# Decoder layer with selective scan, cross-attention, feed-forward and routed experts

A Trainium2 kernel in Tile, and a series of changes to it. Each change is traced through the code, then its result is given.

The first part walks 8 batches of 16 state steps: ScalarE makes the decays, GpSimd the products, VectorE the scans, and TensorE sums the outputs into two `acc` banks. Three kinds of generator are woven between the steps: `head` prepares the next batch, `rest` runs attention, feed-forward and routing for the previous one, and `scatter` writes a batch's pair numbers into `tab_d`, each advanced to its next `yield` mostly by `go`. All their matmul results pass through the two `ps` slots of `ps_front`, and `tc.manual_schedule` keeps the code's order on TensorE, ScalarE, VectorE and GpSimd. The second part sorts the routed pairs into expert blocks, fetches weights and tokens over eight lanes, runs the blocks, and stores their rows in `y_d`. A last loop gathers eight rows per token, adds the shared expert and the residual from `x3_d`, and normalizes.

## The inputs

The reference program's inputs, by name, type and shape:

~~~text
x: float32 [8, 256, 256]
ctx_1024: float32 [8, 256, 256]
L0_attn_diff: float32 [4, 256, 256]
L0_attn_h_in_proj_w: float32 [1024, 256]
L0_attn_h_conv_w: float32 [512, 4]
L0_attn_h_conv_b: float32 [512]
L0_attn_h_x_proj_w: float32 [48, 512]
L0_attn_h_dt_proj_w: float32 [512, 16]
L0_attn_h_dt_proj_b: float32 [512]
L0_attn_h_A_log: float32 [512, 16]
L0_attn_h_D_param: float32 [512]
L0_attn_h_out_proj_w: float32 [256, 512]
L0_attn_d_in_proj_w: float32 [1024, 256]
L0_attn_d_conv_w: float32 [512, 4]
L0_attn_d_conv_b: float32 [512]
L0_attn_d_x_proj_w: float32 [48, 512]
L0_attn_d_dt_proj_w: float32 [512, 16]
L0_attn_d_dt_proj_b: float32 [512]
L0_attn_d_A_log: float32 [512, 16]
L0_attn_d_D_param: float32 [512]
L0_attn_d_out_proj_w: float32 [256, 512]
L0_xattn_Wq: float32 [256, 256]
L0_xattn_bq: float32 [256]
L0_xattn_Wk: float32 [256, 256]
L0_xattn_bk: float32 [256]
L0_xattn_Wv: float32 [256, 256]
L0_xattn_bv: float32 [256]
L0_xattn_Wo: float32 [256, 256]
L0_xattn_bo: float32 [256]
L0_xattn_W1: float32 [256, 1024]
L0_xattn_b1: float32 [1024]
L0_xattn_W2: float32 [1024, 256]
L0_xattn_b2: float32 [256]
L0_xattn_ln1_g: float32 [256]
L0_xattn_ln1_b: float32 [256]
L0_xattn_ln2_g: float32 [256]
L0_xattn_ln2_b: float32 [256]
L0_ffn_router_w: float32 [160, 256]
L0_ffn_expert_bias: float32 [160]
L0_ffn_w_gate: float32 [160, 128, 256]
L0_ffn_w_down: float32 [160, 256, 128]
L0_ffn_w_gate_shared: float32 [128, 256]
L0_ffn_w_down_shared: float32 [256, 128]
~~~

## The kernel

This version passes the check below.

~~~python
from contextlib import ExitStack
import concourse.bass as bass
import concourse.tile as tile
from concourse import mybir
from concourse.bass_types import dram_disjoint_views
from concourse.masks import make_identity
from concourse._compat import with_exitstack
F32 = mybir.dt.float32
AF = mybir.ActivationFunctionType
ALU = mybir.AluOpType
AX = mybir.AxisListType
P = 128
B, S, D = 8, 256, 256
KD = D // P
TT = S // P
DI = 512
KI = DI // P
NS = 16
RK = 16
NTAP = 4
FF = 1024
KF = FF // P
NE = 160
TOPK = 8
ROUTED_SCALE = 2.5
EPS = 1e-5
NG = 4
LEAD = 3
NT = 512
T = B * S
NTT = T // P
NBLK = T * TOPK // P + NE
QB = -(-NBLK // P)
LANES = 8
USUAL = T * TOPK // P + NE // 2 + LANES
PER = T // P
BIG = float(1 << 20)
C_CONVW = 0
C_CONVB = C_CONVW + KI * NTAP
C_DTB = C_CONVB + KI
C_D = C_DTB + KI
C_ALOG = C_D + KI
C_BQ = C_ALOG + KI * NS
C_BK = C_BQ + KD
C_B1 = C_BK + KD
C_G1 = C_B1 + KF
C_H1 = C_G1 + KD
C_END = C_H1 + KD
R_BV, R_BO, R_B2, R_G1, R_H1, R_G2, R_H2 = (i * D for i in range(7))
R_EB = 7 * D
R_END = R_EB + NE
@with_exitstack
def decoder_layer(
    ctx: ExitStack,
    tc: tile.TileContext,
    x: bass.AP,
    x_t: bass.AP,
    cx: bass.AP,
    cx_t: bass.AP,
    in_w: bass.AP,
    xp_w: bass.AP,
    dt_w: bass.AP,
    out_w: bass.AP,
    attn_w: bass.AP,
    w1: bass.AP,
    w2: bass.AP,
    router: bass.AP,
    cols: bass.AP,
    rows: bass.AP,
    experts: bass.AP,
    shared: bass.AP,
    out: bass.AP,
):
    nc = tc.nc
    PSUM = bass.MemoryType.PSUM
    keep = ctx.enter_context(tc.tile_pool(name="keep", bufs=1))
    pools = {}
    small = ctx.enter_context(tc.tile_pool(name="small", bufs=4))
    dram = ctx.enter_context(tc.tile_pool(name="dram", bufs=1, space=bass.MemoryType.DRAM))
    ident = keep.tile([P, P], F32, name="ident")
    make_identity(nc, ident)
    eps = keep.tile([P, 1], F32, name="eps")
    nc.vector.memset(eps, EPS)
    x3_t = keep.tile([P, KD, B * S], F32, name="x3_t")
    x3_d = dram.tile([T, D], F32, name="x3_d")
    y_d = dram.tile([NBLK * P, D], F32, name="y_d")
    tab_d = dram.tile([NE * T, 1], F32, name="tab_d")
    tab_views = dram_disjoint_views(tab_d, NTT * TOPK)
    wts_all = keep.tile([P, NTT, TOPK], F32, name="wts_all")
    which_all = keep.tile([P, NTT, TOPK], F32, name="which_all")
    place_all = keep.tile([P, NTT, TOPK], F32, name="place_all")
    first_place = keep.tile([P, NE], F32, name="first_place")
    nc.gpsimd.iota(first_place, pattern=[[T, NE]], base=0, channel_multiplier=0, allow_small_or_imprecise_dtypes=True)
    so_far = keep.tile([P, NE], F32, name="so_far")
    nc.gpsimd.iota(so_far, pattern=[[T // P, NE]], base=0, channel_multiplier=0, allow_small_or_imprecise_dtypes=True)
    tiny = keep.tile([P, 1], F32, name="tiny")
    nc.vector.memset(tiny, 1e-9)
    expert_no = keep.tile([P, NE], F32, name="expert_no")
    nc.gpsimd.iota(expert_no, pattern=[[1, NE]], base=0, channel_multiplier=0, allow_small_or_imprecise_dtypes=True)
    pair_no = keep.tile([P, NTT, TOPK], F32, name="pair_no")
    nc.gpsimd.iota(
        pair_no, pattern=[[P * TOPK, NTT], [1, TOPK]], base=0, channel_multiplier=TOPK,
        allow_small_or_imprecise_dtypes=True,
    )
    ones = keep.tile([P, P], F32, name="ones")
    nc.vector.memset(ones, 1.0)
    before_me = keep.tile([P, P], F32, name="before_me")
    nc.gpsimd.affine_select(
        out=before_me, in_=ones, pattern=[[1, P]], compare_op=ALU.is_gt, fill=0.0, base=0, channel_multiplier=-1
    )
    def bank(name):
        return pools["ps"].tile([P, NT], F32, tag="ps", name=name)
    def exps():
        return nc.scalar.preload_act_table_set("natural_log_exp_and_others")
    def scaling(src, name):
        st = small.tile([P, TT, 6], F32, tag="st", name=f"st_{name}")
        mv = small.tile([P, TT, 2], F32, tag="mv", name=f"mv_{name}")
        rs = small.tile([P, TT], F32, tag="rs", name=f"rs_{name}")
        nm = small.tile([P, TT], F32, tag="nm", name=f"nm_{name}")
        nb = small.tile([P, TT], F32, tag="nb", name=f"nb_{name}")
        for c in range(TT):
            nc.vector.bn_stats(st[:, c, :], src[:, c, :])
        for c in range(TT):
            nc.vector.bn_aggr(mv[:, c, :], st[:, c, :])
        nc.scalar.activation(rs, mv[:, :, 1], AF.Ln, bias=eps)
        nc.scalar.activation(rs, rs, AF.Exp, scale=-0.5)
        nc.scalar.activation(nm, mv[:, :, 0], AF.Identity, scale=-1.0)
        for c in range(TT):
            nc.scalar.activation(nb[:, c : c + 1], nm[:, c : c + 1], AF.Identity, scale=rs[:, c : c + 1])
        return rs, nb
    def layernorm(dst, src, name):
        rs, nb = scaling(src, name)
        for c in range(TT):
            nc.scalar.activation(
                dst[:, c, :], src[:, c, :], AF.Identity, bias=nb[:, c : c + 1], scale=rs[:, c : c + 1]
            )
    def turned(src, name):
        pt = bank(f"pt_{name}").rearrange("p (k t) -> p k t", k=KD)
        for k in range(KD):
            for c in range(TT):
                nc.tensor.transpose(pt[:, k, c * P : (c + 1) * P], src[:, c, k * P : (k + 1) * P], ident)
        return pt
    def mid(row, n):
        return row[:, None, :].to_broadcast([P, n, row.shape[-1]])
    with ExitStack() as first:
        wts = first.enter_context(tc.tile_pool(name="wts", bufs=1))
        m1 = first.enter_context(tc.tile_pool(name="m1", bufs=1))
        m2 = first.enter_context(tc.tile_pool(name="m2", bufs=2))
        m3 = first.enter_context(tc.tile_pool(name="m3", bufs=3))
        m4 = first.enter_context(tc.tile_pool(name="m4", bufs=4))
        pools["ps"] = first.enter_context(tc.tile_pool(name="ps_front", bufs=2, space=PSUM))
        acc = first.enter_context(tc.tile_pool(name="acc_front", bufs=2, space=PSUM))
        held = first.enter_context(tc.tile_pool(name="held", bufs=1, space=PSUM))
        a1 = first.enter_context(tc.tile_pool(name="a1", bufs=1))
        a2 = first.enter_context(tc.tile_pool(name="a2", bufs=2))
        dr = first.enter_context(tc.tile_pool(name="dr", bufs=2, space=bass.MemoryType.DRAM))
        def weight(src, k, n, name):
            t = wts.tile([P, k, n], F32, name=name)
            nc.sync.dma_start(t, src.rearrange("(k p) n -> p k n", p=P))
            return t
        def load_x(b):
            xt = m2.tile([P, KD, S], F32, tag="xt", name=f"xt_{b}")
            nc.sync.dma_start(xt, x_t[:, b, :].rearrange("(k p) t -> p k t", p=P))
            return xt
        cv = wts.tile([P, C_END], F32, name="cv")
        nc.sync.dma_start(cv, cols)
        xt0 = load_x(0)
        in_sb = weight(in_w, KD, 2 * DI, "in_sb")
        xp_sb = weight(xp_w, KI, RK + 2 * NS, "xp_sb")
        dt_sb = wts.tile([RK, DI], F32, name="dt_sb")
        nc.sync.dma_start(dt_sb, dt_w)
        out_sb = weight(out_w, KI, D, "out_sb")
        rv = wts.tile([P, R_END], F32, name="rv")
        nc.sync.dma_start(rv, rows.partition_broadcast(P))
        wq, wk, wv, wo = (weight(attn_w[i], KD, D, f"attn_w{i}") for i in range(4))
        w1_sb = weight(w1, KD, FF, "w1_sb")
        w2_sb = weight(w2, KF, D, "w2_sb")
        rt_sb = weight(router, KD, NE, "rt_sb")
        none = wts.tile([P, D], F32, name="none")
        nc.gpsimd.memset(none, BIG)
        def fill():
            w = none.shape[-1]
            v = tab_d.rearrange("(i p n) o -> p i (n o)", p=P, n=w // 2)
            nc.sync.dma_start(v, none[:, None, : w // 2].to_broadcast([P, NE * T * 2 // (P * w), w // 2]))
            nc.sync.dma_start(
                y_d[USUAL * P :, :].rearrange("(p a n) d -> p a (n d)", p=P, n=w // D),
                none[:, None, :].to_broadcast([P, (NBLK - USUAL) * D // w, w]),
            )
        na = wts.tile([P, KI * NS], F32, name="na")
        exps()
        nc.scalar.activation(na, cv[:, C_ALOG : C_ALOG + KI * NS], AF.Exp)
        nc.vector.tensor_scalar_mul(na, na, -1.0)
        hb = rv[:, R_H1 : R_H1 + D]
        diag = wts.tile([P, KI, P], F32, name="diag")
        for k in range(KI):
            nc.vector.tensor_scalar_mul(diag[:, k, :], ident, cv[:, C_D + k : C_D + k + 1])
        decay = [held.tile([P, 2, S], F32, name=f"decay{j}") for j in range(KI // 2)]
        for t in decay:
            nc.vector.memset(t[:, :, 0:1], 0.0)
        states = held.tile([P, KI, S], F32, name="states")
        states_f = states.rearrange("p k t -> p (k t)")
        def head(b, xt, made):
            u = m1.tile([P, KI, S], F32, tag="u", name=f"u_{b}")
            sz = m2.tile([P, KI, S], F32, tag="sz", name=f"sz_{b}")
            def projected(j):
                pj = bank(f"pj_{b}_{j}").rearrange("p (e t) -> p e t", e=2)
                for e in range(2):
                    o = (2 * j + e) * P
                    for k in range(KD):
                        nc.tensor.matmul(
                            pj[:, e, :], in_sb[:, k, o : o + P], xt[:, k, :], start=(k == 0), stop=(k == KD - 1)
                        )
                return pj
            for j in range(KI // 2):
                pj = projected(j)
                yield
                for e in range(2):
                    k = 2 * j + e
                    nc.scalar.activation(
                        u[:, k, :], pj[:, e, :], AF.Identity, bias=cv[:, C_CONVB + k : C_CONVB + k + 1],
                        scale=cv[:, C_CONVW + (k + 1) * NTAP - 1 : C_CONVW + (k + 1) * NTAP],
                    )
                yield
                for e in range(2):
                    k = 2 * j + e
                    for i in range(NTAP - 1):
                        late = NTAP - 1 - i
                        nc.vector.scalar_tensor_tensor(
                            u[:, k, late:], pj[:, e, : S - late],
                            cv[:, C_CONVW + k * NTAP + i : C_CONVW + k * NTAP + i + 1], u[:, k, late:], ALU.mult, ALU.add,
                        )
                    if e == 0:
                        yield
            for j in range(KI // 2):
                pz = projected(KI // 2 + j)
                yield
                nc.scalar.copy(sz[:, 2 * j : 2 * j + 2, :], pz)
            nc.scalar.activation(u, u, AF.Silu)
            nc.scalar.activation(sz, sz, AF.Silu)
            exps()
            px = bank(f"px_{b}")
            for k in range(KI):
                nc.tensor.matmul(px[: RK + 2 * NS, :S], xp_sb[:, k, :], u[:, k, :], start=(k == 0), stop=(k == KI - 1))
            yield
            xd = m2.tile([RK + 2 * NS, S], F32, tag="xd", name=f"xd_{b}")
            nc.scalar.copy(xd, px[: RK + 2 * NS, :S])
            bc_d = dr.tile([2, NS, S], F32, tag="bc_d", name=f"bc_d_{b}")
            nc.sync.dma_start(bc_d.rearrange("a n t -> (a n) t"), xd[RK:, :])
            made["bc_d"] = bc_d
            v = m1.tile([P, KI, S], F32, tag="v", name=f"v_{b}")
            e = m1.tile([P, KI, S], F32, tag="e", name=f"e_{b}")
            delta = m2.tile([P, KI, S], F32, tag="delta", name=f"delta_{b}")
            for j in range(KI // 2):
                pd = bank(f"pd_{b}_{j}").rearrange("p (e t) -> p e t", e=2)
                for i in range(2):
                    k = 2 * j + i
                    nc.tensor.matmul(pd[:, i, :], dt_sb[:, k * P : (k + 1) * P], xd[:RK, :], start=True, stop=True)
                yield
                for i in range(2):
                    k = 2 * j + i
                    nc.scalar.activation(
                        v[:, k, :], pd[:, i, :], AF.Identity, bias=cv[:, C_DTB + k : C_DTB + k + 1]
                    )
            nc.scalar.activation(e, v, AF.Abs)
            yield
            nc.scalar.activation(e, e, AF.Exp, scale=-1.0)
            nc.scalar.activation(delta, e, AF.Identity, bias=ones[:, 0:1])
            yield
            nc.vector.scalar_tensor_tensor(e, delta, 1.0, e, ALU.subtract, ALU.subtract)
            nc.scalar.preload_act_table_set("natural_log")
            nc.scalar.activation(delta, delta, AF.Ln)
            exps()
            nc.gpsimd.tensor_sub(delta, delta, e)
            yield
            yield
            nc.vector.scalar_tensor_tensor(delta, v, 0.0, delta, ALU.max, ALU.add)
            du = m2.tile([P, KI, S], F32, tag="du", name=f"du_{b}")
            nc.gpsimd.tensor_mul(du, delta, u)
            made.update(u=u, sz=sz, delta=delta, du=du)
        def bc_load(b, i, n, bc_d):
            t = m2.tile([P, NG, S], F32, tag=f"bc{i}", name=f"bc{i}_{b}_{n}")
            nc.sync.dma_start(t, bc_d[i, n : n + NG, :].partition_broadcast(P))
            return t
        def product(b, n, made):
            if n % NG == 0:
                made["b_rows"] = bc_load(b, 0, n, made["bc_d"])
            g = m4.tile([P, KI, S], F32, tag="g", name=f"g_{b}_{n}")
            nc.gpsimd.tensor_mul(g, made["du"], mid(made["b_rows"][:, n % NG, :], KI))
            made[n] = g.rearrange("p k t -> p (k t)")
        def decays(b, n, made):
            for k in range(KI):
                nc.scalar.activation(
                    decay[k // 2][:, k % 2, 1:], made["delta"][:, k, 1:], AF.Exp,
                    scale=na[:, k * NS + n : k * NS + n + 1],
                )
        def scans(b, n, made):
            gf = made.pop(n)
            for j in range(KI // 2):
                part = slice(j * NT, (j + 1) * NT)
                nc.vector.tensor_tensor_scan(
                    states_f[:, part], decay[j].rearrange("p k t -> p (k t)"), gf[:, part], 0.0, ALU.mult, ALU.add
                )
        def output(b, n, made):
            if n % NG == 0:
                made["c_rows"] = bc_load(b, 1, n, made["bc_d"])
            h = m3.tile([P, KI, S], F32, tag="h", name=f"h_{b}_{n}")
            hf = h.rearrange("p k t -> p (k t)")
            nc.vector.tensor_mul(h, states, mid(made["c_rows"][:, n % NG, :], KI))
            if n == 0:
                made["ya"] = [acc.tile([P, NT], F32, tag="acc", name=f"ya_{b}_{j}") for j in range(KI // 2)]
            ya, u = made["ya"], made["u"]
            for j in range(KI // 2):
                nc.tensor.matmul(ya[j], ident, hf[:, j * NT : (j + 1) * NT], start=(n == 0), stop=(n == NS - 1))
            if n == 0:
                for k in range(KI):
                    nc.tensor.matmul(
                        ya[k // 2][:, (k % 2) * S : (k % 2 + 1) * S], diag[:, k, :], u[:, k, :],
                        start=False, stop=False,
                    )
        def rest(b, sz, ya):
            xn = a2.tile([P, TT, D], F32, tag="xn", name=f"xn_{b}")
            nc.sync.dma_start(xn, x[b].rearrange("(c p) d -> p c d", p=P))
            ct = a2.tile([P, KD, S], F32, tag="ct", name=f"ct_{b}")
            nc.sync.dma_start(ct, cx_t[:, b, :].rearrange("(k p) t -> p k t", p=P))
            cn = a2.tile([P, TT, D], F32, tag="cn", name=f"cn_{b}")
            nc.sync.dma_start(cn, cx[b].rearrange("(c p) d -> p c d", p=P))
            for j in range(KI // 2):
                g = sz[:, 2 * j : 2 * j + 2, :].rearrange("p k t -> p (k t)")
                nc.vector.tensor_mul(g, g, ya[j])
            yield
            po = bank(f"po_{b}").rearrange("p (c d) -> p c d", c=TT)
            for c in range(TT):
                for k in range(KI):
                    nc.tensor.matmul(
                        po[:, c, :], sz[:, k, c * P : (c + 1) * P], out_sb[:, k, :],
                        start=(k == 0), stop=(k == KI - 1),
                    )
            yield
            def projected(w, src, name):
                pp = bank(f"p{name}_{b}").rearrange("p (m t) -> p m t", m=KD)
                for m in range(KD):
                    for k in range(KD):
                        nc.tensor.matmul(
                            pp[:, m, :], w[:, k, m * P : (m + 1) * P], src[:, k, :], start=(k == 0), stop=(k == KD - 1)
                        )
                return pp
            def biased(pp, bias, name):
                dst = a1.tile([P, KD, S], F32, tag=name, name=f"{name}_{b}")
                for m in range(KD):
                    nc.scalar.activation(dst[:, m, :], pp[:, m, :], AF.Identity, bias=cv[:, bias + m : bias + m + 1])
                return dst
            pk = projected(wk, ct, "kt")
            yield
            nc.vector.tensor_add(xn, xn, po)
            kt = biased(pk, C_BK, "kt")
            x1 = a2.tile([P, TT, D], F32, tag="x1", name=f"x1_{b}")
            layernorm(x1, xn, f"x1_{b}")
            yield
            val = a1.tile([P, TT, D], F32, tag="val", name=f"val_{b}")
            pv = bank(f"pv_{b}").rearrange("p (c d) -> p c d", c=TT)
            for c in range(TT):
                for k in range(KD):
                    nc.tensor.matmul(
                        pv[:, c, :], ct[:, k, c * P : (c + 1) * P], wv[:, k, :], start=(k == 0), stop=(k == KD - 1)
                    )
            yield
            nc.vector.tensor_add(val, pv, mid(rv[:, R_BV : R_BV + D], TT))
            pt = turned(x1, f"x1_{b}")
            yield
            x1t = a1.tile([P, KD, S], F32, tag="x1t", name=f"x1t_{b}")
            nc.scalar.copy(x1t, pt)
            pq = projected(wq, x1t, "qt")
            yield
            qt = biased(pq, C_BQ, "qt")
            x2 = a1.tile([P, TT, D], F32, tag="x2", name=f"x2_{b}")
            nc.vector.scalar_tensor_tensor(x2, cn, 2.0, x1, ALU.mult, ALU.add)
            nc.gpsimd.tensor_add(x2, x2, mid(rv[:, R_BO : R_BO + D], TT))
            nc.gpsimd.tensor_add(x1, x1, mid(rv[:, R_H2 : R_H2 + D], TT))
            psc = bank(f"psc_{b}").rearrange("p (c t) -> p c t", c=TT)
            for c in range(TT):
                for k in range(KD):
                    nc.tensor.matmul(
                        psc[:, c, :], qt[:, k, c * P : (c + 1) * P], kt[:, k, :], start=(k == 0), stop=(k == KD - 1)
                    )
            yield
            yield
            scale = 1.0 / 16.0
            top = small.tile([P, TT], F32, tag="top", name=f"top_{b}")
            nc.vector.tensor_reduce(top, psc, AX.X, ALU.max)
            nc.scalar.activation(top, top, AF.Identity, scale=-scale)
            total = small.tile([P, TT], F32, tag="total", name=f"total_{b}")
            prob = a1.tile([P, TT, S], F32, tag="prob", name=f"prob_{b}")
            for c in range(TT):
                nc.scalar.activation(
                    prob[:, c, :], psc[:, c, :], AF.Exp, bias=top[:, c : c + 1], scale=scale,
                    accum_out=total[:, c : c + 1],
                )
            yield
            nc.vector.reciprocal(total, total)
            pt = turned(prob, f"prob_{b}")
            yield
            prob_t = a1.tile([P, TT, S], F32, tag="prob_t", name=f"prob_t_{b}")
            nc.scalar.copy(prob_t, pt)
            pat = bank(f"pat_{b}").rearrange("p (m t) -> p m t", m=KD)
            for m in range(KD):
                for c in range(TT):
                    nc.tensor.matmul(
                        pat[:, m, :], val[:, c, m * P : (m + 1) * P], prob_t[:, c, :],
                        start=(c == 0), stop=(c == TT - 1),
                    )
            yield
            at = a1.tile([P, KD, S], F32, tag="x1t", name=f"at_{b}")
            nc.scalar.copy(at, pat)
            pm = bank(f"pm_{b}").rearrange("p (c d) -> p c d", c=TT)
            for c in range(TT):
                for k in range(KD):
                    nc.tensor.matmul(
                        pm[:, c, :], at[:, k, c * P : (c + 1) * P], wo[:, k, :], start=(k == 0), stop=(k == KD - 1)
                    )
            yield
            yield
            for c in range(TT):
                nc.vector.scalar_tensor_tensor(
                    x2[:, c, :], pm[:, c, :], total[:, c : c + 1], x2[:, c, :], ALU.mult, ALU.add
                )
            layernorm(x2, x2, f"x2_{b}")
            yield
            yield
            pt = turned(x2, f"x2_{b}")
            yield
            x2t = a1.tile([P, KD, S], F32, tag="x2t", name=f"x2t_{b}")
            for k in range(KD):
                nc.scalar.activation(
                    x2t[:, k, :], pt[:, k, :], AF.Identity, bias=cv[:, C_H1 + k : C_H1 + k + 1],
                    scale=cv[:, C_G1 + k : C_G1 + k + 1],
                )
            nc.gpsimd.tensor_mul(x2, x2, mid(rv[:, R_G1 : R_G1 + D], TT))
            nc.gpsimd.tensor_add(x2, x2, mid(hb, TT))
            ht = a1.tile([P, KF, S], F32, tag="ht", name=f"ht_{b}")
            for j in range(KF // 2):
                ph = bank(f"ph_{b}_{j}").rearrange("p (e t) -> p e t", e=2)
                for i in range(2):
                    f = 2 * j + i
                    for k in range(KD):
                        nc.tensor.matmul(
                            ph[:, i, :], w1_sb[:, k, f * P : (f + 1) * P], x2t[:, k, :],
                            start=(k == 0), stop=(k == KD - 1),
                        )
                yield
                for i in range(2):
                    f = 2 * j + i
                    nc.scalar.activation(ht[:, f, :], ph[:, i, :], AF.Relu, bias=cv[:, C_B1 + f : C_B1 + f + 1])
            pf = bank(f"pf_{b}").rearrange("p (c d) -> p c d", c=TT)
            for c in range(TT):
                for f in range(KF):
                    nc.tensor.matmul(
                        pf[:, c, :], ht[:, f, c * P : (c + 1) * P], w2_sb[:, f, :], start=(f == 0), stop=(f == KF - 1)
                    )
                yield
            yield
            nc.vector.tensor_add(x2, x2, pf)
            layernorm(x2, x2, f"ff_{b}")
            yield
            nc.gpsimd.tensor_mul(x2, x2, mid(rv[:, R_G2 : R_G2 + D], TT))
            nc.gpsimd.tensor_add(x2, x2, x1)
            yield
            yield
            x3 = a1.tile([P, TT, D], F32, tag="x2t", name=f"x3_{b}")
            layernorm(x3, x2, f"x3_{b}")
            nc.sync.dma_start(x3_d[b * S : (b + 1) * S, :].rearrange("(c p) d -> p c d", p=P), x3)
            yield
            yield
            pt = turned(x3, f"x3_{b}")
            yield
            xt = x3_t[:, :, b * S : (b + 1) * S]
            nc.scalar.copy(xt, pt)
            pl = bank(f"pl_{b}")[:, : TT * NE].rearrange("p (c e) -> p c e", c=TT)
            for c in range(TT):
                for k in range(KD):
                    nc.tensor.matmul(
                        pl[:, c, :], xt[:, k, c * P : (c + 1) * P], rt_sb[:, k, :], start=(k == 0), stop=(k == KD - 1)
                    )
            yield
            pr = a1.tile([P, TT, NE], F32, tag="pr", name=f"pr_{b}")
            nc.vector.tensor_add(pr, pl, mid(rv[:, R_EB : R_EB + NE], TT))
            nc.scalar.activation(pr, pr, AF.Sigmoid)
            exps()
            yield
            yield
            chosen = a1.tile([P, TT, NE], F32, tag="chosen", name=f"chosen_{b}")
            best = small.tile([P, TT, TOPK], F32, tag="best", name=f"best_{b}")
            which = small.tile([P, TT, TOPK], mybir.dt.uint32, tag="which", name=f"which_{b}")
            whichf = small.tile([P, TT, TOPK], F32, tag="whichf", name=f"whichf_{b}")
            den = small.tile([P, TT], F32, tag="den", name=f"den_{b}")
            for c in range(TT):
                nc.vector.max(best[:, c, :], pr[:, c, :])
                nc.vector.match_replace(chosen[:, c, :], best[:, c, :], pr[:, c, :], -1.0)
            nc.scalar.activation(chosen, chosen, AF.Relu, scale=-1.0)
            for c in range(TT):
                nc.vector.max_index(which[:, c, :], best[:, c, :], pr[:, c, :])
            nc.gpsimd.tensor_copy(whichf, which)
            nc.vector.tensor_reduce(den, best, AX.X, ALU.add)
            nc.scalar.activation(den, den, AF.Identity, bias=tiny)
            yield
            pn = bank(f"pn_{b}")
            for c in range(TT):
                at = pn[:, c * NE : (c + 1) * NE]
                nc.tensor.matmul(at, before_me, chosen[:, c, :], start=True, stop=False)
                nc.tensor.matmul(at, ones, so_far, start=False, stop=True)
                nc.gpsimd.tensor_add(so_far, so_far, chosen[:, c, :])
            nc.vector.reciprocal(den, den)
            yield
            yield
            place = place_all[:, b * TT : (b + 1) * TT, :]
            placei = small.tile([P, TT, TOPK], mybir.dt.int32, tag="placei", name=f"placei_{b}")
            expert = small.tile([P, TT, TOPK], mybir.dt.int32, tag="expert", name=f"expert_{b}")
            for c in range(TT):
                at = pn[:, c * NE : (c + 1) * NE]
                key = a1.tile([P, NE], F32, tag="key", name=f"key_{b}_{c}")
                nc.vector.scalar_tensor_tensor(key, at, 1.0, chosen[:, c, :], ALU.add, ALU.mult)
                nc.vector.max(place[:, c, :], key)
            nc.vector.tensor_scalar_add(place, place, -1.0)
            nc.vector.tensor_copy(placei, place)
            nc.vector.tensor_single_scalar(expert, placei, T.bit_length() - 1, op=ALU.logical_shift_right)
            ordered = which_all[:, b * TT : (b + 1) * TT, :]
            nc.vector.tensor_copy(ordered, expert)
            scattered.append(scatter(b, placei))
            yield
            for c in range(TT):
                i = b * TT + c
                match = a1.tile([P, TOPK, TOPK], F32, tag="match", name=f"match_{b}_{c}")
                nc.vector.tensor_tensor(
                    match, ordered[:, c, :, None].to_broadcast([P, TOPK, TOPK]),
                    whichf[:, c, None, :].to_broadcast([P, TOPK, TOPK]), ALU.is_equal,
                )
                nc.vector.tensor_mul(match, match, best[:, c, None, :].to_broadcast([P, TOPK, TOPK]))
                nc.vector.tensor_reduce(wts_all[:, i, :], match, AX.X, ALU.add)
                nc.vector.tensor_scalar(
                    wts_all[:, i, :], wts_all[:, i, :], den[:, c : c + 1], ROUTED_SCALE, ALU.mult, ALU.mult
                )
        def scatter(b, placei):
            for c in range(TT):
                for j in range(TOPK):
                    i = b * TT + c
                    nc.gpsimd.indirect_dma_start(
                        out=tab_views[i * TOPK + j], out_offset=bass.IndirectOffsetOnAxis(ap=placei[:, c, j : j + 1], axis=0),
                        in_=pair_no[:, i, j : j + 1], in_offset=None,
                    )
                    if j % 2:
                        yield
        def go(stages):
            while stages:
                try:
                    return next(stages[0])
                except StopIteration:
                    stages.pop(0)
        rows_made = [{} for _ in range(B)]
        heads, rests, scattered = [], [], []
        E_ = mybir.EngineType
        with tc.manual_schedule(engines={E_.PE, E_.Activation, E_.DVE, E_.Pool}):
            for _ in head(0, xt0, rows_made[0]):
                pass
            nc.gpsimd.tensor_add(hb, hb, rv[:, R_B2 : R_B2 + D])
            steps = [(b, n) for b in range(B) for n in range(NS)]
            ahead = 0
            for i, (b, n) in enumerate(steps):
                made = rows_made[b]
                if n == 0:
                    if b + 1 < B:
                        heads.append(head(b + 1, load_x(b + 1), rows_made[b + 1]))
                    if b == 0:
                        product(0, 0, made)
                        ahead = 1
                        decays(0, 0, made)
                        fill()
                if n == NS - 2:
                    while heads:
                        go(heads)
                scans(b, n, made)
                while ahead < min(i + LEAD + 1, len(steps)) and "du" in rows_made[steps[ahead][0]]:
                    product(*steps[ahead], rows_made[steps[ahead][0]])
                    ahead += 1
                if i + 1 < len(steps):
                    decays(*steps[i + 1], rows_made[steps[i + 1][0]])
                if n == 0 and b > 0:
                    before = rows_made[b - 1]
                    rests.append(rest(b - 1, before["sz"], before["ya"]))
                    next(rests[-1])
                else:
                    go(rests)
                if n % 2 == 0:
                    go(heads)
                output(b, n, made)
                go(rests)
                go(heads)
                go(scattered)
                if len(rests) > 1:
                    go(rests)
            rests.append(rest(B - 1, made["sz"], made["ya"]))
            while rests:
                go(rests)
            while scattered:
                go(scattered)
    I32 = mybir.dt.int32
    blk = ctx.enter_context(tc.tile_pool(name="blk", bufs=1))
    pools["ps"] = ctx.enter_context(tc.tile_pool(name="ps", bufs=4, space=PSUM))
    acc = ctx.enter_context(tc.tile_pool(name="acc", bufs=4, space=PSUM))
    b2 = ctx.enter_context(tc.tile_pool(name="b2", bufs=2))
    b3 = ctx.enter_context(tc.tile_pool(name="b3", bufs=3))
    b4 = ctx.enter_context(tc.tile_pool(name="b4", bufs=4))
    sh = blk.tile([P, KD * P + D], F32, name="sh")
    nc.sync.dma_start(sh, shared)
    nblk = blk.tile([P, NE], F32, name="nblk")
    nblki = blk.tile([P, NE], I32, name="nblki")
    upto = blk.tile([P, NE], F32, name="upto")
    total = bank("total")[:, :NE]
    nc.tensor.matmul(total, ones, so_far, start=True, stop=True)
    nc.vector.tensor_sub(nblk, total, first_place)
    nc.vector.tensor_scalar_add(nblk, nblk, float(P - 1))
    nc.vector.tensor_copy(nblki, nblk)
    nc.vector.tensor_single_scalar(nblki, nblki, 7, op=ALU.logical_shift_right)
    nc.vector.tensor_copy(nblk, nblki)
    nc.vector.tensor_tensor_scan(upto, ones[:, 0:1].to_broadcast([P, NE]), nblk, 0.0, ALU.mult, ALU.add)
    moved = blk.tile([P, NE], F32, name="moved")
    nc.vector.tensor_sub(moved, upto, nblk)
    nc.vector.scalar_tensor_tensor(moved, moved, float(P), first_place, ALU.mult, ALU.subtract)
    slot = blk.tile([P, NTT, TOPK], F32, name="slot")
    sloti = blk.tile([P, NTT, TOPK], I32, name="sloti")
    turn = blk.tile([P, QB], I32, name="turn")
    nc.gpsimd.iota(turn, pattern=[[P, QB]], base=0, channel_multiplier=1)
    lanei = blk.tile([P, QB], I32, name="lanei")
    nc.vector.tensor_single_scalar(lanei, turn, LANES - 1, op=ALU.bitwise_and)
    nc.vector.tensor_single_scalar(turn, turn, LANES.bit_length() - 1, op=ALU.logical_shift_right)
    step = blk.tile([P, QB], F32, name="step")
    nc.vector.tensor_copy(step, turn)
    block_no = blk.tile([P, QB], F32, name="block_no")
    nc.vector.tensor_copy(block_no, lanei)
    leni = blk.tile([P, 1], I32, name="leni")
    lane_len = blk.tile([P, 1], F32, name="lane_len")
    nc.vector.tensor_scalar_add(lane_len, upto[:, NE - 1 : NE], float(LANES - 1))
    nc.vector.tensor_copy(leni, lane_len)
    nc.vector.tensor_single_scalar(leni, leni, LANES.bit_length() - 1, op=ALU.logical_shift_right)
    nc.vector.tensor_copy(lane_len, leni)
    lane_ends = blk.tile([P, LANES], F32, name="lane_ends")
    for i in range(LANES):
        nc.vector.tensor_scalar_mul(lane_ends[:, i : i + 1], lane_len, float(i + 1))
    nc.vector.scalar_tensor_tensor(
        block_no, block_no, lane_len, step, ALU.mult, ALU.add
    )
    past = blk.tile([P, QB], F32, name="past")
    nc.vector.tensor_scalar(past, step, lane_len, float(2 * NBLK), ALU.is_ge, ALU.mult)
    nc.vector.tensor_add(block_no, block_no, past)
    of_expert = blk.tile([P, QB], F32, name="of_expert")
    row = blk.tile([P, QB], F32, name="row")
    rowi = blk.tile([P, QB], I32, name="rowi")
    for q in range(QB):
        junk = b2.tile([P, NE], F32, tag="junk", name=f"bjunk_{q}")
        nc.vector.scalar_tensor_tensor(
            junk, upto, block_no[:, q : q + 1], nblk, ALU.is_le, ALU.mult, accum_out=row[:, q : q + 1]
        )
        junk = b2.tile([P, NE], F32, tag="junk", name=f"ejunk_{q}")
        nc.vector.tensor_scalar(
            junk, upto, block_no[:, q : q + 1], None, ALU.is_le, ALU.add, accum_out=of_expert[:, q : q + 1]
        )
    nc.vector.tensor_sub(row, block_no, row)
    nc.vector.scalar_tensor_tensor(row, of_expert, float(PER), row, ALU.mult, ALU.add)
    nc.vector.tensor_copy(rowi, row)
    pairs = blk.tile([P, QB * P], I32, name="pairs")
    tokens = blk.tile([P, QB * P], I32, name="tokens")
    experts_at = blk.tile([P, QB * P], I32, name="experts_at")
    of_row = blk.tile([P, QB * P], F32, name="of_row")
    for q in range(QB):
        got = b2.tile([P, P], F32, tag="got", name=f"got_{q}")
        nc.vector.memset(got, BIG)
        nc.gpsimd.indirect_dma_start(
            out=got, out_offset=None, in_=tab_d.rearrange("(r n) o -> r (n o)", n=P),
            in_offset=bass.IndirectOffsetOnAxis(ap=rowi[:, q : q + 1], axis=0),
            bounds_check=NE * PER - 1, oob_is_err=False,
        )
        pq = bank(f"pq_{q}")
        nc.tensor.transpose(pq[:, :P], got, ident)
        nc.vector.tensor_copy(pairs[:, q * P : (q + 1) * P], pq[:, :P])
        de = b2.tile([P, P], F32, tag="de", name=f"de_{q}")
        nc.vector.tensor_scalar_mul(de, ident, of_expert[:, q : q + 1])
        pe = bank(f"pe_{q}")
        nc.tensor.matmul(pe[:, :P], ones, de, start=True, stop=True)
        nc.vector.tensor_copy(of_row[:, q * P : (q + 1) * P], pe[:, :P])
    nc.vector.tensor_single_scalar(tokens, pairs, 3, op=ALU.logical_shift_right)
    same = blk.tile([P, QB * P], F32, name="same")
    nc.vector.memset(same[:, :LANES], 0.0)
    nc.vector.tensor_tensor(same[:, LANES:], of_row[:, LANES:], of_row[:, : QB * P - LANES], ALU.is_equal)
    nc.vector.scalar_tensor_tensor(of_row, same, float(NE), of_row, ALU.mult, ALU.max)
    nc.vector.tensor_copy(experts_at, of_row)
    we = [blk.tile([P, KD * P + D], F32, name=f"we{i}") for i in range(LANES)]
    xg = [blk.tile([P, D], F32, name=f"xg{i}") for i in range(LANES)]
    for t in xg:
        nc.gpsimd.memset(t, 0.0)
    diags = blk.tile([P, NTT, TOPK, P], F32, name="diags")
    hs = blk.tile([P, T], F32, name="hs")
    def fetch(i):
        w = we[i % LANES]
        ev = nc.values_load(
            experts_at[0:1, i : i + 1], engines=[mybir.EngineType.SP], min_val=0, max_val=NE - 1,
            skip_runtime_bounds_check_because="the number past the last expert makes the DMA skip",
        )
        nc.sync.dma_start(
            w, experts[bass.ds(ev, 1), :, :].rearrange("o p n -> p (o n)"),
            bounds_check="skip_entire_dma",
        )
        nc.gpsimd.indirect_dma_start(
            out=xg[i % LANES], out_offset=None, in_=x3_d,
            in_offset=bass.IndirectOffsetOnAxis(ap=tokens[:, i : i + 1], axis=0),
            bounds_check=T - 1, oob_is_err=False,
        )
    def block(i):
        w = we[i % LANES]
        x = xg[i % LANES]
        pt = bank(f"bt_{i}")[:, : KD * P]
        for k in range(KD):
            nc.tensor.transpose(pt[:, k * P : (k + 1) * P], x[:, k * P : (k + 1) * P], ident)
        xt = b3.tile([P, KD * P], F32, tag="bx", name=f"bx_{i}")
        nc.vector.tensor_copy(xt, pt)
        ph = bank(f"bh_{i}")[:, :P]
        for k in range(KD):
            nc.tensor.matmul(
                ph, w[:, k * P : (k + 1) * P], xt[:, k * P : (k + 1) * P], start=(k == 0), stop=(k == KD - 1)
            )
        g = b3.tile([P, P], F32, tag="bg", name=f"bg_{i}")
        nc.scalar.activation(g, ph, AF.Silu)
        py = acc.tile([P, NT], F32, tag="acc", name=f"by_{i}")[:, :D]
        nc.tensor.matmul(py, g, w[:, KD * P :], start=True, stop=True)
        y = b4.tile([P, D], F32, tag="bo", name=f"bo_{i}")
        if i % 2:
            nc.scalar.copy(y, py)
        else:
            nc.vector.tensor_copy(y, py)
        nc.sync.dma_start(y_d[i * P : (i + 1) * P, :], y)
    def slots():
        lo = blk.tile([P, NTT * TOPK], I32, name="lo")
        bi = blk.tile([P, NTT * TOPK], I32, name="bi")
        bf = blk.tile([P, NTT * TOPK], F32, name="bf")
        lane = blk.tile([P, NTT * TOPK], F32, name="lane")
        flat = sloti.rearrange("p i j -> p (i j)")
        nc.vector.tensor_copy(flat, slot.rearrange("p i j -> p (i j)"))
        nc.vector.tensor_single_scalar(lo, flat, P - 1, op=ALU.bitwise_and)
        nc.vector.tensor_single_scalar(bi, flat, P.bit_length() - 1, op=ALU.logical_shift_right)
        nc.vector.tensor_copy(bf, bi)
        nc.vector.tensor_scalar(lane, bf, lane_ends[:, 0:1], None, ALU.is_ge)
        for i in range(1, LANES - 1):
            nc.vector.scalar_tensor_tensor(lane, bf, lane_ends[:, i : i + 1], lane, ALU.is_ge, ALU.add)
        jump = blk.tile([P, 1], F32, name="jump")
        nc.vector.tensor_scalar(jump, lane_len, float(-LANES), 1.0, ALU.mult, ALU.add)
        nc.vector.tensor_scalar_mul(lane, lane, jump)
        nc.vector.scalar_tensor_tensor(bf, bf, float(LANES), lane, ALU.mult, ALU.add)
        lof = lane
        nc.vector.tensor_copy(lof, lo)
        nc.vector.scalar_tensor_tensor(bf, bf, float(P), lof, ALU.mult, ALU.add)
        nc.vector.tensor_copy(flat, bf)
    def aside(i):
        for j in range(TOPK):
            nc.vector.tensor_scalar_mul(diags[:, i, j, :], ident, wts_all[:, i, j : j + 1])
            junk = b2.tile([P, NE], F32, tag="junk", name=f"sjunk_{i}_{j}")
            nc.vector.scalar_tensor_tensor(
                junk, expert_no, which_all[:, i, j : j + 1], moved, ALU.is_equal, ALU.mult,
                accum_out=slot[:, i, j : j + 1],
            )
        nc.vector.tensor_add(slot[:, i, :], slot[:, i, :], place_all[:, i, :])
        if i % 4 == 0:
            ph = bank(f"sh_{i}")
            t0 = i * P
            for k in range(KD):
                nc.tensor.matmul(
                    ph, sh[:, k * P : (k + 1) * P], x3_t[:, k, t0 : t0 + NT], start=(k == 0), stop=(k == KD - 1)
                )
            nc.scalar.activation(hs[:, t0 : t0 + NT], ph, AF.Silu)
    for i in range(LANES - 1):
        fetch(i)
    for i in range(USUAL):
        if i + LANES - 1 < USUAL:
            fetch(i + LANES - 1)
        block(i)
        if i % 8 == 4 and i // 8 < NTT:
            aside(i // 8)
        if i == 8 * NTT:
            slots()
    more = nc.values_load(leni[0:1, 0:1], min_val=1, max_val=NBLK // LANES)
    with tc.If(more > USUAL // LANES):
        for i in range(USUAL, USUAL + LANES - 1):
            fetch(i)
        for i in range(USUAL, NBLK):
            if i + LANES - 1 < NBLK:
                fetch(i + LANES - 1)
            block(i)
    tc.keep_in_program_order(exps())
    for b in range(B):
        xs = b2.tile([P, TT, D], F32, tag="xs", name=f"xs_{b}")
        nc.sync.dma_start(xs, x3_d[b * S : (b + 1) * S, :].rearrange("(c p) d -> p c d", p=P))
        on = b2.tile([P, TT, D], F32, tag="on", name=f"on_{b}")
        pn = acc.tile([P, NT], F32, tag="acc", name=f"yn_{b}").rearrange("p (c d) -> p c d", c=TT)
        for c in range(TT):
            i = b * TT + c
            y8 = b4.tile([P, TOPK, D], F32, tag="y8", name=f"y8_{i}")
            for j in range(TOPK):
                nc.gpsimd.indirect_dma_start(
                    out=y8[:, j, :], out_offset=None, in_=y_d,
                    in_offset=bass.IndirectOffsetOnAxis(ap=sloti[:, i, j : j + 1], axis=0),
                )
            nc.tensor.matmul(pn[:, c, :], hs[:, i * P : (i + 1) * P], sh[:, KD * P :], start=True, stop=False)
            for j in range(TOPK):
                nc.tensor.matmul(pn[:, c, :], diags[:, i, j, :], y8[:, j, :], start=False, stop=(j == TOPK - 1))
        nc.vector.tensor_add(xs, xs, pn)
        layernorm(on, xs, f"on_{b}")
        nc.sync.dma_start(out[b].rearrange("(c p) d -> p c d", p=P), on)
def laid_out(inputs):
    import numpy as np
    def get(name):
        return np.asarray(inputs[name])
    def columns(v, width=1):
        return v.reshape(-1, P, width).transpose(1, 0, 2).reshape(P, -1)
    a, m, f = "L0_attn_h_", "L0_xattn_", "L0_ffn_"
    gate = get(f + "w_gate").transpose(0, 2, 1).reshape(NE, KD, P, P).transpose(2, 0, 1, 3).reshape(P, NE, KD * P)
    down = get(f + "w_down").transpose(2, 0, 1)
    both = np.concatenate([gate, down], axis=2).transpose(1, 0, 2)
    gate_s = get(f + "w_gate_shared").T.reshape(KD, P, P).transpose(1, 0, 2).reshape(P, -1)
    arrays = {
        "x": get("x"),
        "x_t": get("x").transpose(2, 0, 1),
        "cx": get("ctx_1024"),
        "cx_t": get("ctx_1024").transpose(2, 0, 1),
        "in_w": get(a + "in_proj_w").T,
        "xp_w": get(a + "x_proj_w").T,
        "dt_w": get(a + "dt_proj_w").T,
        "out_w": get(a + "out_proj_w").T,
        "attn_w": np.stack([get(m + n) for n in ("Wq", "Wk", "Wv", "Wo")]),
        "w1": get(m + "W1"),
        "w2": get(m + "W2"),
        "router": get(f + "router_w").T,
        "cols": np.concatenate(
            [
                columns(get(a + "conv_w"), NTAP),
                columns(get(a + "conv_b")),
                columns(get(a + "dt_proj_b")),
                columns(get(a + "D_param")),
                columns(get(a + "A_log"), NS),
                columns(get(m + "bq")),
                columns(get(m + "bk")),
                columns(get(m + "b1")),
                columns(get(m + "ln1_g")),
                columns(get(m + "ln1_b")),
            ],
            axis=1,
        ),
        "rows": np.concatenate(
            [get(m + n) for n in ("bv", "bo", "b2", "ln1_g", "ln1_b", "ln2_g", "ln2_b")] + [get(f + "expert_bias")]
        ),
        "experts": both,
        "shared": np.concatenate([gate_s, get(f + "w_down_shared").T], axis=1),
    }
    return {n: np.ascontiguousarray(v) for n, v in arrays.items()}
def kernel(**inputs):
    import concourse.bacc as bacc
    from concourse.bass_utils import run_bass_kernel_spmd
    nc = bacc.Bacc("TRN2", target_bir_lowering=False, num_devices=1)
    arrays, args = {}, []
    for name, a in laid_out(inputs).items():
        arrays[f"in_{name}_dram"] = a
        args.append(
            nc.dram_tensor(f"in_{name}_dram", a.shape, mybir.dt.from_np(a.dtype), kind="ExternalInput").ap()
        )
    args.append(nc.dram_tensor("out_0_dram", (B, S, D), F32, kind="ExternalOutput").ap())
    with tile.TileContext(nc) as tc:
        decoder_layer(tc, *args)
    r = run_bass_kernel_spmd(nc, [arrays], core_ids=[0])
    return r.results[0]["out_0_dram"]
~~~

## The check

Each version is built for the chip and then run in the instruction-level simulator with its race detector on. The run must end, and the outputs must be finite and agree with the reference within bounds. A version can fail by a data race (a PSUM bank conflict among them), a semaphore race, a deadlock, NaN or inf, wrong values, a read of memory that it has not written, or a refusal by the build. The simulator fills memory that was never written with NaN and refuses most reads of bytes that still belong to an earlier tile. Tile gives a tile its slot at its first write; tiles of one tag take their slots in the order in which the code first writes them, while other ready work may be reordered; a deadlock over slots is found when the kernel is built.

## Change 1, to the kernel above

~~~diff
--- before.py
+++ after.py
@@ -216,18 +216,14 @@
                 yield
                 for e in range(2):
                     k = 2 * j + e
+                    tap = [cv[:, C_CONVW + k * NTAP + i : C_CONVW + k * NTAP + i + 1] for i in range(NTAP)]
                     nc.scalar.activation(
-                        u[:, k, :], pj[:, e, :], AF.Identity, bias=cv[:, C_CONVB + k : C_CONVB + k + 1],
-                        scale=cv[:, C_CONVW + (k + 1) * NTAP - 1 : C_CONVW + (k + 1) * NTAP],
-                    )
-                yield
-                for e in range(2):
-                    k = 2 * j + e
+                        u[:, k, :], pj[:, e, :], AF.Identity, bias=cv[:, C_CONVB + k : C_CONVB + k + 1], scale=tap[-1]
+                    )
                     for i in range(NTAP - 1):
                         late = NTAP - 1 - i
                         nc.vector.scalar_tensor_tensor(
-                            u[:, k, late:], pj[:, e, : S - late],
-                            cv[:, C_CONVW + k * NTAP + i : C_CONVW + k * NTAP + i + 1], u[:, k, late:], ALU.mult, ALU.add,
+                            u[:, k, late:], pj[:, e, : S - late], tap[i], u[:, k, late:], ALU.mult, ALU.add
                         )
                     if e == 0:
                         yield
@@ -271,7 +267,6 @@
             nc.scalar.activation(delta, delta, AF.Ln)
             exps()
             nc.gpsimd.tensor_sub(delta, delta, e)
-            yield
             yield
             nc.vector.scalar_tensor_tensor(delta, v, 0.0, delta, ALU.max, ALU.add)
             du = m2.tile([P, KI, S], F32, tag="du", name=f"du_{b}")
@@ -327,7 +322,6 @@
             for j in range(KI // 2):
                 g = sz[:, 2 * j : 2 * j + 2, :].rearrange("p k t -> p (k t)")
                 nc.vector.tensor_mul(g, g, ya[j])
-            yield
             po = bank(f"po_{b}").rearrange("p (c d) -> p c d", c=TT)
             for c in range(TT):
                 for k in range(KI):
@@ -588,8 +582,6 @@
                     next(rests[-1])
                 else:
                     go(rests)
-                if n % 2 == 0:
-                    go(heads)
                 output(b, n, made)
                 go(rests)
                 go(heads)
~~~

The change merges the convolution stages in `head`, removes a `yield` after `tensor_sub` and the one before `po` in `rest`, and drops the extra `go(heads)`. Two things are to be checked: whether the two `ps` slots suffice when `po` is first written while an older `rest` and a `head` still use banks, and whether `delta` and `du` are made before `decays` and `product` use them.

`rest` now writes `po` in its first segment and takes 37 resumptions. In batch 1, rest(0) receives 32. At b = 2, n = 0, `next(rests[-1])` makes rest(1) write its `po`; `go(rests)` gives rest(0) its 33rd resumption, `go(heads)` makes head(3) write its first `pj`, and `if len(rests) > 1` gives rest(0) its 34th, which writes `pn`. Two `ps` slots exist, and `po` and `pj` hold them.

`manual_schedule` keeps the code's order on VectorE. `pj` is freed by the taps, put there at n = 1 and n = 2 after that step's second `go(rests)`. `po` is freed by `nc.vector.tensor_add(xn, xn, po)` in rest(1), which is resumed only once rest(0) ends. Ahead of both stands rest(0)'s 36th resumption at n = 1, whose `key` instruction reads `pn`. So `pn` waits for a slot, both slots wait for VectorE, and VectorE waits at `key` for `pn`.

`head` has 12 yields, so its 13th resumption makes `delta` and `du` at n = 12, before `product` asks at n = 13. That place holds; the circle over `ps` does not open.

Verdict: it deadlocks.

Result: the version deadlocked.

~~~text
DeadlockException: Deadlock detected!
Tile xn_3_2290 (needed by I-2291, InstDMACopy from kernel.py::317) is waiting for a slot of tag 'xn' of pool 'a2' (bufs=2); all of that tag's slots are held by xn_1_1081, xn_2_1689.
Tile ct_3_2292 (needed by I-2293, InstDMACopy from kernel.py::319) is waiting for a slot of tag 'ct' of pool 'a2' (bufs=2); all of that tag's slots are held by ct_1_1083, ct_2_1691.
Tile cn_3_2294 (needed by I-2295, InstDMACopy from kernel.py::321) is waiting for a slot of tag 'cn' of pool 'a2' (bufs=2); all of that tag's slots are held by cn_1_1085, cn_2_1693.
Tile xt_5_2280 (needed by I-2281, InstDMACopy from kernel.py::163) is waiting for a slot of tag 'xt' of pool 'm2' (bufs=2); all of that tag's slots are held by xt_3_1071, xt_4_1679.
[cut]
~~~

## Change 2, to the kernel above

~~~diff
--- before.py
+++ after.py
@@ -111,7 +111,7 @@
     def bank(name):
         return pools["ps"].tile([P, NT], F32, tag="ps", name=name)
     def exps():
-        return nc.scalar.preload_act_table_set("natural_log_exp_and_others")
+        nc.scalar.preload_act_table_set("natural_log_exp_and_others")
     def scaling(src, name):
         st = small.tile([P, TT, 6], F32, tag="st", name=f"st_{name}")
         mv = small.tile([P, TT, 2], F32, tag="mv", name=f"mv_{name}")
@@ -588,8 +588,6 @@
                     next(rests[-1])
                 else:
                     go(rests)
-                if n % 2 == 0:
-                    go(heads)
                 output(b, n, made)
                 go(rests)
                 go(heads)
@@ -791,7 +789,6 @@
             if i + LANES - 1 < NBLK:
                 fetch(i + LANES - 1)
             block(i)
-    tc.keep_in_program_order(exps())
     for b in range(B):
         xs = b2.tile([P, TT, D], F32, tag="xs", name=f"xs_{b}")
         nc.sync.dma_start(xs, x3_d[b * S : (b + 1) * S, :].rearrange("(c p) d -> p c d", p=P))
~~~

The change makes `exps` return nothing, removes the extra `go(heads)` on even steps, and deletes the `keep_in_program_order` call before the final loop. Two things are to be checked: whether the final `layernorm` calls get the right activation table without that call, and whether the slower `head` still completes `delta` and `du` before the next batch's `decays` and `product`.

The value of `exps()` is used only in `tc.keep_in_program_order(exps())`, which the change deletes. The final `layernorm` needs `Ln`, `Exp` and `Identity` after the `Silu` of `block`. The Trainium skill, page "ScalarE: Activation LUTs", states that a compiler pass puts a load before each activation that needs one. The kernel already rests on that: `nc.scalar.activation(g, ph, AF.Silu)` has no preload.

`head` has 15 yields and takes 16 resumptions. Steps 0 to 13 give 14, and `while heads` at n = 14 gives two more before `scans`. `product` tests for `"du"` and takes up the next batch at n = 14; `decays` for it comes at n = 15.

The slower `head` keeps its first `pj` until n = 3. In batch 2, `pn` joins it at n = 1 and `key` reads `pn` in that step, before `po` is written at n = 2. `pk`, also at n = 2, is a third bank, but `tensor_add(xn, xn, po)` follows on VectorE with nothing before it there that reads `pk`, so `po` gives up its slot. In the other batches too, `head` holds at most one bank, `rest` holds two only with `po` and `pk`, and no VectorE instruction before `tensor_add` reads `pk`.

Verdict: it passes the check.

Result: the version passed the check.

## Change 3, on top of change 2

~~~diff
--- before.py
+++ after.py
@@ -216,18 +216,14 @@
                 yield
                 for e in range(2):
                     k = 2 * j + e
+                    tap = [cv[:, C_CONVW + k * NTAP + i : C_CONVW + k * NTAP + i + 1] for i in range(NTAP)]
                     nc.scalar.activation(
-                        u[:, k, :], pj[:, e, :], AF.Identity, bias=cv[:, C_CONVB + k : C_CONVB + k + 1],
-                        scale=cv[:, C_CONVW + (k + 1) * NTAP - 1 : C_CONVW + (k + 1) * NTAP],
-                    )
-                yield
-                for e in range(2):
-                    k = 2 * j + e
+                        u[:, k, :], pj[:, e, :], AF.Identity, bias=cv[:, C_CONVB + k : C_CONVB + k + 1], scale=tap[-1]
+                    )
                     for i in range(NTAP - 1):
                         late = NTAP - 1 - i
                         nc.vector.scalar_tensor_tensor(
-                            u[:, k, late:], pj[:, e, : S - late],
-                            cv[:, C_CONVW + k * NTAP + i : C_CONVW + k * NTAP + i + 1], u[:, k, late:], ALU.mult, ALU.add,
+                            u[:, k, late:], pj[:, e, : S - late], tap[i], u[:, k, late:], ALU.mult, ALU.add
                         )
                     if e == 0:
                         yield
@@ -267,11 +263,8 @@
             nc.scalar.activation(delta, e, AF.Identity, bias=ones[:, 0:1])
             yield
             nc.vector.scalar_tensor_tensor(e, delta, 1.0, e, ALU.subtract, ALU.subtract)
-            nc.scalar.preload_act_table_set("natural_log")
             nc.scalar.activation(delta, delta, AF.Ln)
-            exps()
             nc.gpsimd.tensor_sub(delta, delta, e)
-            yield
             yield
             nc.vector.scalar_tensor_tensor(delta, v, 0.0, delta, ALU.max, ALU.add)
             du = m2.tile([P, KI, S], F32, tag="du", name=f"du_{b}")
@@ -327,7 +320,6 @@
             for j in range(KI // 2):
                 g = sz[:, 2 * j : 2 * j + 2, :].rearrange("p k t -> p (k t)")
                 nc.vector.tensor_mul(g, g, ya[j])
-            yield
             po = bank(f"po_{b}").rearrange("p (c d) -> p c d", c=TT)
             for c in range(TT):
                 for k in range(KI):
~~~

The change merges the convolution stages in `head`, drops the table preloads around `Ln` and a `yield`, and removes the `yield` before `po` in `rest`. Two things are to be checked: whether `Ln` runs with a table set that contains it, and whether the readers that free the two `ps` slots precede, on their engines, any wait for `pn` when `po` and `pj` are also live.

In `head`, `exps()` follows the two `Silu` activations, and in `rest` it follows the `Sigmoid`. `Abs`, `Exp` and `Identity` lie between, so `natural_log_exp_and_others` is active at `Ln`. The Trainium skill, page "ScalarE: Activation LUTs", lists both exp and ln in that set. The table is no longer that of `natural_log`; this bears on values alone, which a run computes after the build.

The two `ps` slots are filled at b = 2, n = 0. `next(rests[-1])` takes rest(1) straight through to the `po` matmuls, and the step's one `go(heads)` writes head(3)'s `pj`. rest(0) has had 32 of its 37 resumptions in batch 1; this step adds the 33rd and, through `if len(rests) > 1`, the 34th, which needs a slot for `pn`.

At n = 1 the 36th resumption puts `key`, a reader of `pn`, on VectorE. Only afterwards come head(3)'s taps, which free `pj`, and rest(1)'s `tensor_add(xn, xn, po)`, which frees `po`. VectorE keeps code order, so `key` waits for `pn`, `pn` for a slot, and each slot for an instruction behind `key`.

Verdict: it deadlocks.

Result: the version deadlocked.

~~~text
DeadlockException: Deadlock detected!
Tile xn_3_2280 (needed by I-2281, InstDMACopy from kernel.py::315) is waiting for a slot of tag 'xn' of pool 'a2' (bufs=2); all of that tag's slots are held by xn_1_1075, xn_2_1681.
Tile ct_3_2282 (needed by I-2283, InstDMACopy from kernel.py::317) is waiting for a slot of tag 'ct' of pool 'a2' (bufs=2); all of that tag's slots are held by ct_1_1077, ct_2_1683.
Tile cn_3_2284 (needed by I-2285, InstDMACopy from kernel.py::319) is waiting for a slot of tag 'cn' of pool 'a2' (bufs=2); all of that tag's slots are held by cn_1_1079, cn_2_1685.
Tile xt_5_2270 (needed by I-2271, InstDMACopy from kernel.py::163) is waiting for a slot of tag 'xt' of pool 'm2' (bufs=2); all of that tag's slots are held by xt_3_1065, xt_4_1671.
[cut]
~~~

## Change 4, to the kernel above

~~~diff
--- before.py
+++ after.py
@@ -216,13 +216,10 @@
                 yield
                 for e in range(2):
                     k = 2 * j + e
+                    tap = [cv[:, C_CONVW + k * NTAP + i : C_CONVW + k * NTAP + i + 1] for i in range(NTAP)]
                     nc.scalar.activation(
-                        u[:, k, :], pj[:, e, :], AF.Identity, bias=cv[:, C_CONVB + k : C_CONVB + k + 1],
-                        scale=cv[:, C_CONVW + (k + 1) * NTAP - 1 : C_CONVW + (k + 1) * NTAP],
-                    )
-                yield
-                for e in range(2):
-                    k = 2 * j + e
+                        u[:, k, :], pj[:, e, :], AF.Identity, bias=cv[:, C_CONVB + k : C_CONVB + k + 1], scale=tap[-1]
+                    )
                     for i in range(NTAP - 1):
                         late = NTAP - 1 - i
                         nc.vector.scalar_tensor_tensor(
@@ -267,11 +264,8 @@
             nc.scalar.activation(delta, e, AF.Identity, bias=ones[:, 0:1])
             yield
             nc.vector.scalar_tensor_tensor(e, delta, 1.0, e, ALU.subtract, ALU.subtract)
-            nc.scalar.preload_act_table_set("natural_log")
             nc.scalar.activation(delta, delta, AF.Ln)
-            exps()
             nc.gpsimd.tensor_sub(delta, delta, e)
-            yield
             yield
             nc.vector.scalar_tensor_tensor(delta, v, 0.0, delta, ALU.max, ALU.add)
             du = m2.tile([P, KI, S], F32, tag="du", name=f"du_{b}")
@@ -327,7 +321,6 @@
             for j in range(KI // 2):
                 g = sz[:, 2 * j : 2 * j + 2, :].rearrange("p k t -> p (k t)")
                 nc.vector.tensor_mul(g, g, ya[j])
-            yield
             po = bank(f"po_{b}").rearrange("p (c d) -> p c d", c=TT)
             for c in range(TT):
                 for k in range(KI):
@@ -582,21 +575,15 @@
                     ahead += 1
                 if i + 1 < len(steps):
                     decays(*steps[i + 1], rows_made[steps[i + 1][0]])
-                if n == 0 and b > 0:
-                    before = rows_made[b - 1]
-                    rests.append(rest(b - 1, before["sz"], before["ya"]))
-                    next(rests[-1])
-                else:
-                    go(rests)
-                if n % 2 == 0:
-                    go(heads)
+                go(rests)
                 output(b, n, made)
                 go(rests)
                 go(heads)
                 go(scattered)
                 if len(rests) > 1:
                     go(rests)
-            rests.append(rest(B - 1, made["sz"], made["ya"]))
+                if n == NS - 1:
+                    rests.append(rest(b, made["sz"], made["ya"]))
             while rests:
                 go(rests)
             while scattered:
~~~

The change merges two `head` stages, drops the `Ln` preloads and two further `yield`s, removes the extra `go(heads)`, and appends each `rest` at its batch's last step, started by `go(rests)`. Two things are to be checked: whether `rest` reads both `ya` tiles before the next batch's `output` needs their `acc` slots, and whether `head` finishes before `decays` needs its `delta`.

`acc_front` has two slots, and a batch's `ya` takes both. `nc.vector.tensor_mul(g, g, ya[j])` in the first segment of `rest` reads them last. rest(0) starts at b = 1, n = 0, before `output`, so batch 1 gets its slots. `rest` takes 37 resumptions, and batch 1 supplies 32. rest(1) is appended behind it, so at b = 2, n = 0 `go(rests)` resumes rest(0) for the 33rd time, and `output` then needs slots that batch 1's `ya` still holds.

TensorE, in code order, stands at `nc.tensor.matmul(ya[j], ident, ...)`. Behind it rest(0)'s 34th resumption queues the `pn` matmuls. At n = 1 the 36th puts `key`, a reader of `pn`, on VectorE; the 37th ends rest(0), and only then does rest(1) queue its `tensor_mul`. So `ya` waits for `tensor_mul`, that stands behind `key`, `key` waits for `pn`, and `pn` stands behind `ya`.

`head` takes 13 resumptions and makes `delta` and `du` at n = 12, before `decays` at n = 15. The dropped `natural_log` preload bears on values only, and the build stops before any is computed.

Verdict: it deadlocks.

Result: the version deadlocked.

~~~text
DeadlockException: Deadlock detected!
Tile xn_3_2406 (needed by I-2407, InstDMACopy from kernel.py::316) is waiting for a slot of tag 'xn' of pool 'a2' (bufs=2); all of that tag's slots are held by xn_1_1153, xn_2_1779.
Tile ct_3_2408 (needed by I-2409, InstDMACopy from kernel.py::318) is waiting for a slot of tag 'ct' of pool 'a2' (bufs=2); all of that tag's slots are held by ct_1_1155, ct_2_1781.
Tile cn_3_2410 (needed by I-2411, InstDMACopy from kernel.py::320) is waiting for a slot of tag 'cn' of pool 'a2' (bufs=2); all of that tag's slots are held by cn_1_1157, cn_2_1783.
Tile xt_5_2270 (needed by I-2271, InstDMACopy from kernel.py::163) is waiting for a slot of tag 'xt' of pool 'm2' (bufs=2); all of that tag's slots are held by xt_3_1065, xt_4_1665.
[cut]
~~~
